# Decoder layer: grouped self-attention, quantised cross-attention, expert feed-forward

A Trainium2 kernel in raw Bass, and a series of changes to it. Each change is traced through the code, then its result is given.

The first phase walks eight 128-token tiles through a software pipeline in which, at step s, each engine queue works on several tiles at once: projection for tile s, scores for s - 1, softmax for s - 2, values for s - 3, the first norm for s - 4, cross-attention for s - 5 and the second norm for s - 6. Before the loop settles, step -1 sums and splits the weights into high and low parts, so that each projection product is taken as three matmuls. Tiles rotate through two or three buffers (`o_sb`, `o_tok`, `pg`, `res`), with DRAM scratch tensors used to change layouts, and the second phase reads `x2_dram` and `w2_dram` for the feed-forward. Within each phase, ordering between queues and DMAs comes from counting semaphores: compute producers increment once per tile, block or part of a tile, DMAs by 16, and a consumer or slot re-user waits for the matching count or for one that implies it.

## The inputs

The reference program's inputs, by name, type and shape:

~~~text
x: float32 [2, 512, 1024]
ctx_4096: float32 [2, 1024, 1024]
L0_attn_Wq: float32 [1024, 32, 32]
L0_attn_bq: float32 [32, 32]
L0_attn_Wk: float32 [1024, 32, 8]
L0_attn_bk: float32 [32, 8]
L0_attn_Wv: float32 [1024, 32, 8]
L0_attn_bv: float32 [32, 8]
L0_xattn_x1_scale: float32 [1]
L0_xattn_x1_zp: float32 [1]
L0_xattn_x2_scale: float32 [1]
L0_xattn_x2_zp: float32 [1]
L0_ffn_gate_w: float32 [1024, 8]
L0_ffn_up_w: float32 [1024, 2048]
L0_ffn_down_w: float32 [2048, 1024]
L0_ffn_fc1_w: float32 [1024, 512]
L0_ffn_fc2_w: float32 [512, 1024]
L0_ffn_expert_w: float32 [512, 512]
L0_ffn_ln_gamma: float32 [1024]
L0_ffn_ln_beta: float32 [1024]
~~~

## The kernel

This version passes the check below. Parts that the changes do not touch are left out, as marked.

~~~python
from contextlib import ExitStack
import concourse.bass as bass
from concourse import mybir
F32 = mybir.dt.float32
F32R = mybir.dt.float32r
BF16 = mybir.dt.bfloat16
ALU = mybir.AluOpType
ACT = mybir.ActivationFunctionType
AX = mybir.AxisListType
P = 128
BATCH, SEQ, EMB = 2, 512, 1024
TOKENS = BATCH * SEQ
TILES = TOKENS // P
HEADS, GROUPS = 32, 8
REP = HEADS // GROUPS
HD = EMB // HEADS
GD = GROUPS * HD
QKV = 3 * GD
KT = EMB // P
CTX = 1024
HID, LAT, EXPERTS = 2048, 512, 8
BANK = 512
NH = EMB // BANK
NG = P // 16
JQ = 4
TQ = 4
BT = SEQ // P
EPS = 1e-5
QMAX, QMID = 255.0, 128.0
MAGIC = 1.5 * 2.0 ** 23
def split_products(stationary, moving):
    (s_hi, s_lo), (m_hi, m_lo) = stationary, moving
    return ((s_hi, m_hi), (s_hi, m_lo), (s_lo, m_hi))
def attention_and_cross(nc, so, args, qkv_dram, o_dram, x2_dram, w2_dram):
    w_hi, w_lo, bias, ident = so["w_hi"], so["w_lo"], so["bias"], so["ident"]
    maskj, maskt, qp = so["maskj"], so["maskt"], so["quant"]
    CK = CTX // P
    XR = 3
    MT = LAT // P
    with ExitStack() as ctx:
        sb = lambda name, shape, dt: ctx.enter_context(nc.sbuf_tensor(name, shape, dt))
        ps = lambda name, shape, dt: ctx.enter_context(nc.psum_tensor(name, shape, dt))
        sem = lambda name: ctx.enter_context(nc.semaphore(name))
        x_sb = sb("x_sb", [P, 2, EMB], F32)
        xT_hi, xT_lo = sb("xT_hi", [P, 2, KT, P], F32R), sb("xT_lo", [P, 2, KT, P], F32R)
        qkv_sb = sb("qkv_sb", [P, 2, 3, GD], F32)
        pg = sb("pg", [P, 2, 3, NG, HD], F32)
        q_bd, k_bd = sb("q_bd", [P, 2, NG, JQ, HD], F32), sb("k_bd", [P, 2, NG, TQ, HD], F32)
# ... lines 49 to 52 left out
        s_rec = sb("s_rec", [P, 2, NG * TQ], F32)
        o_sb = sb("o_sb", [P, 2, NG, HD], F32)
        o_tok = sb("o_tok", [P, 2, GD], F32)
        res = sb("res", [P, XR, EMB], F32)
        y_sb = sb("y_sb", [P, EMB], F32)
        q1 = sb("q1", [P, 2, EMB], BF16)
# ... lines 59 to 70 left out
        flat = lambda a: a.rearrange("p a n c -> p (a n c)")
        wq_slots = [res[:, i] for i in range(XR)] + [x[:, i].rearrange("p n j d -> p (n j d)") for x in (q_bd, k_bd, v_bd) for i in range(2)]
        wkv_slots = [x[:, i * 2 * GD:(i + 1) * 2 * GD] for x, slots in ((flat(smT[:]), 4), (pg[:].rearrange("p a c n d -> p (a c n d)"), 3), (flat(vT[:]), 1))
                     for i in range(slots)]
# ... lines 75 to 77 left out
        bq_raw = sm[:, 1].rearrange("p a e -> p (a e)")
        bkv_raw = flat(o_sb[:])
        exT_hi, exT_lo = [x[:].rearrange("p a k c -> p (a k c)").rearrange("p (m l) -> p m l", m=MT) for x in (xT_hi, xT_lo)]
        fc2_hi, fc2_lo = [w[:].rearrange("p k c -> p (k c)")[:, 0:MT * EMB].rearrange("p (m n) -> p m n", m=MT) for w in (w_hi, w_lo)]
# ... lines 82 to 88 left out
        pg_in = [sem("pg_in0"), sem("pg_in1")]
        o_in = [sem("o_in0"), sem("o_in1")]
        res_in = [sem(f"res_in{i}") for i in range(XR)]
        qkv_st = [sem("qkv_st0"), sem("qkv_st1")]
        o_st = [sem("o_st0"), sem("o_st1")]
        x2_st = [sem(f"x2_st{i}") for i in range(XR)]
        names = """xT_ready xT_hi_done xT_lo_done qkv_ready qkv_evac q_bd_done k_bd_done vT_done v_bd_done
            scores_ready max_done sub_done exp_done sum_done rec_done norm_done smT_done av_ready o_part o_done
            pre_done st1_done mv1_done ve1_done rstd1_done x1_done relu_done magic_done q1_done q1T_ready q1T_done
            xa_ready xa_add rowterm_done x2pre_done st2_done mv2_done ve2_done rstd2_done x2_done
            c_relu c_magic c_done col_ready col_done xa_evac x1col_done
            wq_summed w_hi_done w_lo_done ident_zero ident_done consts_done masks_done bias_done quant_done quant2_done
            exT_ready exT_hi_done exT_lo_done fc2_hi_done fc2_lo_done w2_ready w2_evac""".split()
        S = {n: sem(n) for n in names}
# ... lines 103 to 109 left out
        c_tiles = args["ctx"].rearrange("b (k p) e -> (b k) p e", p=P)
        by_group = lambda d, t: d[t * P:(t + 1) * P, :].rearrange("(n a) (g d) -> (a g) n d", n=NG, g=GROUPS)
        @block.sync
        def _(sp):
            def load_x(t):
                if t >= 2:
                    sp.wait_ge(S["xT_ready"], t - 1)
                sp.dma_start(x_sb[:, t % 2], x_tiles[t]).then_inc(x_in[t % 2], 16)
            def load_ctx(c):
                if c >= 2:
                    sp.wait_ge(S["c_done"], c - 1)
                sp.dma_start(c_sb[:, c % 2], c_tiles[c]).then_inc(c_in[c % 2], 16)
            wq = args["Wq"].rearrange("(k p) d h -> k p (d h)", p=P)
            wk = args["Wk"].rearrange("(k p) d h -> k p (d h)", p=P)
            wv = args["Wv"].rearrange("(k p) d h -> k p (d h)", p=P)
            def load_w(k):
                sp.dma_start(wq_raw(k), wq[k]).then_inc(wraw_in[k], 16)
                sp.dma_start(wkv_raw(k)[:, 0:GD], wk[k]).then_inc(wraw_in[k], 16)
                sp.dma_start(wkv_raw(k)[:, GD:2 * GD], wv[k]).then_inc(wraw_in[k], 16)
            load_x(0)
            load_w(0)
            load_w(1)
            row = lambda a: a.rearrange("d h -> (d h)").partition_broadcast(P)
            sp.dma_start(bq_raw, row(args["bq"])).then_inc(bias_in, 16)
            sp.dma_start(bkv_raw[:, 0:GD], row(args["bk"])).then_inc(bias_in, 16)
            sp.dma_start(bkv_raw[:, GD:2 * GD], row(args["bv"])).then_inc(bias_in, 16)
            for i, name in enumerate(("x1_scale", "x1_zp", "x2_scale", "x2_zp")):
                sp.dma_start(qp[:, i:i + 1], args[name].partition_broadcast(P)).then_inc(quant_in, 16)
            for k in range(2, KT):
                load_w(k)
                if k == 4:
                    load_x(1)
            for s in range(TILES + 7):
                if in_range(s):
                    if s + 2 < TILES:
                        load_x(s + 2)
                    load_ctx(2 * s)
                    load_ctx(2 * s + 1)
                if in_range(s - 6):
                    t = s - 6
                    sp.wait_ge(S["x2_done"], t + 1)
                    sp.dma_start(x2_dram[t * P:(t + 1) * P, :], res[:, t % XR]).then_inc(x2_st[t % XR], 16)
                if in_range(s - 3):
                    t = s - 3
                    sp.wait_ge(S["o_done"], t + 1)
                    sp.dma_start(by_group(o_dram, t), o_sb[:, t % 2]).then_inc(o_st[t % 2], 16)
                    if t >= XR:
                        sp.wait_ge(x2_st[t % XR], 16 * (t // XR))
                    else:
                        sp.wait_ge(S["w_lo_done"], KT)
                    sp.dma_start(res[:, t % XR], x_tiles[t]).then_inc(res_in[t % XR], 16)
                    sp.wait_ge(o_st[t % 2], 16 * (t // 2 + 1))
                    if t >= 2:
                        sp.wait_ge(S["pre_done"], t - 1)
                    sp.dma_start(o_tok[:, t % 2], o_dram[t * P:(t + 1) * P, :]).then_inc(o_in[t % 2], 16)
                if in_range(s):
                    sp.wait_ge(S["qkv_evac"], s + 1)
                    sp.dma_start(qkv_dram[:, s * P:(s + 1) * P, :].rearrange("c t x -> t c x"),
                                 qkv_sb[:, s % 2]).then_inc(qkv_st[s % 2], 16)
                    sp.wait_ge(qkv_st[s % 2], 16 * (s // 2 + 1))
                    if s >= 2:
                        sp.wait_ge(S["q_bd_done"], s - 1)
                        sp.wait_ge(S["k_bd_done"], s - 1)
                        sp.wait_ge(S["vT_done"], s - 1)
                    for c in range(3):
                        sp.dma_start(pg[:, s % 2, c], by_group(qkv_dram[c], s)).then_inc(pg_in[s % 2], 16)
                if s == TILES:
                    sp.wait_ge(S["scores_ready"], TILES - 1)
                    for l in range(MT):
                        sp.dma_start(ex_raw[l], args["expert_w"][l * P:(l + 1) * P, :]).then_inc(ex_in, 16)
                    sp.wait_ge(S["xT_ready"], TILES)
                    sp.wait_ge(S["c_done"], BATCH * CK)
                    for m in range(MT):
                        sp.dma_start(fc2_raw[m], args["fc2_w"][m * P:(m + 1) * P, :]).then_inc(fc2_in[m], 16)
                if s == TILES + 5:
                    for l in range(MT):
                        sp.wait_ge(S["w2_evac"], NH * (l + 1))
                        sp.dma_start(w2_dram[l * P:(l + 1) * P, :], w2_sb[l]).then_inc(w2_stored, 16)
            sp.wait_ge(w2_stored, 16 * MT)
            for i in range(XR):
                sp.wait_ge(x2_st[i], 16 * len(range(i, TILES, XR)))
        @block.tensor
        def _(pe):
            def transpose_x(t):
                pe.wait_ge(x_in[t % 2], 16 * (t // 2 + 1))
                if t >= 1:
                    pe.wait_ge(S["xT_lo_done"], t)
                if in_range(t - 6):
                    pe.wait_ge(S["q1T_done"], t - 5)
                for k in range(KT):
                    mm = pe.transpose(tr_ps[:, k], x_sb[:, t % 2, k * P:(k + 1) * P], ident[:])
                mm.then_inc(S["xT_ready"], 1)
            def project(t):
                pe.wait_ge(S["xT_lo_done"], t + 1)
                if t >= 1:
                    pe.wait_ge(S["qkv_evac"], t)
                for k in range(KT):
                    if t == 0:
                        pe.wait_ge(S["w_lo_done"], k + 1)
                    st = [x[:, t % 2, k] for x in (xT_hi, xT_lo)]
                    for i in range(3):
                        for c0, c1 in ((0, BANK), (BANK, QKV)):
                            s, v = split_products(st, [w[:, k, c0:c1] for w in (w_hi, w_lo)])[i]
                            mm = pe.matmul(qkv_ps[:, c0:c1], s, v, start=(k == 0 and i == 0), stop=(k == KT - 1 and i == 2))
                mm.then_inc(S["qkv_ready"], 1)
            def scores(t):
# ... lines 216 to 219 left out
                for n in range(NG):
                    mm = pe.matmul(sc_ps[:, n * TQ:(n + 1) * TQ, :], q_bd[:, t % 2, n], k_bd[:, t % 2, n], start=True, stop=True)
                mm.then_inc(S["scores_ready"], 1)
            def values(t):
                pe.wait_ge(S["smT_done"], t + 1)
                pe.wait_ge(S["v_bd_done"], t + 1)
                if t >= 3:
                    pe.wait_ge(S["xa_evac"], t - 2)
                for n in range(NG):
                    mm = pe.matmul(av_ps[:, n], v_bd[:, t % 2, n], smT[:, t % 2, n], start=True, stop=True)
                mm.then_inc(S["av_ready"], 1)
            def transpose_q1(t):
                pe.wait_ge(S["q1_done"], t + 1)
                pe.wait_ge(S["xT_lo_done"], min(t + 6, TILES))
                if t >= 1:
                    pe.wait_ge(S["q1T_done"], t)
                for k in range(KT):
                    mm = pe.transpose(q1T_ps[:, k], q1[:, t % 2, k * P:(k + 1) * P], so["ident_bf"][:])
                mm.then_inc(S["q1T_ready"], 1)
            def cross(t):
# ... lines 240 to 242 left out
                if t + 3 <= TILES:
                    pe.wait_ge(S["o_done"], t + 3)
                else:
                    pe.wait_ge(S["o_done"], TILES)
                if t >= 1:
                    pe.wait_ge(S["xa_evac"], t)
# ... lines 249 to 260 left out
            def transpose_expert(m):
                pe.wait_ge(ex_in, 16 * MT)
                pe.wait_ge(S["exT_lo_done"] if m else S["qkv_evac"], m if m else TILES)
                for l in range(MT):
                    mm = pe.transpose(qkv_ps[:, l * P:(l + 1) * P], ex_raw[l][:, m * P:(m + 1) * P], ident[:])
                mm.then_inc(S["exT_ready"], 1)
# ... lines 267 to 269 left out
                pe.wait_ge(S["fc2_lo_done"], MT)
                if q >= 2:
                    pe.wait_ge(S["w2_evac"], q - 1)
                for m in range(MT):
                    st = [e[:, m, l * P:(l + 1) * P] for e in (exT_hi, exT_lo)]
                    mv = [f[:, m, n * BANK:(n + 1) * BANK] for f in (fc2_hi, fc2_lo)]
                    for i, (a, b) in enumerate(split_products(st, mv)):
                        mm = pe.matmul(qkv_ps[:, n * BANK:(n + 1) * BANK], a, b, start=(m == 0 and i == 0), stop=(m == MT - 1 and i == 2))
                mm.then_inc(S["w2_ready"], 1)
            pe.wait_ge(S["ident_done"], 1)
            pe.wait_ge(S["masks_done"], 3)
            pe.wait_ge(S["consts_done"], 1)
            for s in steps:
                if in_range(s - 5):
                    transpose_q1(s - 5)
                if in_range(s):
                    project(s)
                if in_range(s + 1):
                    transpose_x(s + 1)
                if in_range(s - 3):
                    values(s - 3)
                if in_range(s - 1):
                    scores(s - 1)
                if in_range(s - 5):
                    cross(s - 5)
                if s == TILES:
                    for m in range(MT):
                        transpose_expert(m)
                if TILES < s <= TILES + 4:
                    w2_product(2 * (s - TILES - 1))
                    w2_product(2 * (s - TILES - 1) + 1)
        @block.scalar
        def _(act):
            def softmax_exp(t):
                act.wait_ge(S["sub_done"], t + 1)
                act.activation(sm[:, t % 2], sm[:, t % 2], ACT.Exp, scale=float(HD) ** -0.5).then_inc(S["exp_done"], 1)
            def query_diagonal(t):
                act.wait_ge(pg_in[t % 2], 48 * (t // 2 + 1))
                if t >= 2:
                    act.wait_ge(S["scores_ready"], t - 1)
                for j in range(JQ):
                    ins = act.activation(q_bd[:, t % 2, :, j, :], pg[:, t % 2, 0], ACT.Copy, scale=maskj[:, j:j + 1])
                ins.then_inc(S["q_bd_done"], 1)
            def q1T_out(t):
                act.wait_ge(S["q1T_ready"], t + 1)
                if t >= 2:
                    act.wait_ge(S["xa_ready"], t - 1)
                act.activation(q1T[:, t % 2], q1T_ps, ACT.Copy).then_inc(S["q1T_done"], 1)
            def quantise_a(t):
                act.wait_ge(S["x1_done"], t + 1)
                if t >= 1:
                    act.wait_ge(S["q1_done"], t)
                act.activation(y_sb[:], res[:, t % XR], ACT.Relu, bias=qp[:, 1:2], scale=qp[:, 4:5]).then_inc(S["relu_done"], 1)
            def quantise_b(t):
                act.wait_ge(S["magic_done"], t + 1)
                if t >= 2:
                    act.wait_ge(S["q1T_ready"], t - 1)
                act.activation(q1[:, t % 2], y_sb[:], ACT.Identity, bias=so["unmagic"][:], accum_out=rowsum[:, t % 4:t % 4 + 1]).then_inc(S["q1_done"], 1)
            def xT_hi_out(t):
                act.wait_ge(S["xT_ready"], t + 1)
                if t >= 2:
                    act.wait_ge(S["qkv_ready"], t - 1)
                act.activation(xT_hi[:, t % 2], tr_ps[:], ACT.Copy).then_inc(S["xT_hi_done"], 1)
            def ctx_a(c):
                act.wait_ge(c_in[c % 2], 16 * (c // 2 + 1))
                act.activation(c_sb[:, c % 2], c_sb[:, c % 2], ACT.Relu, bias=qp[:, 3:4], scale=qp[:, 5:6]).then_inc(S["c_relu"], 1)
            def ctx_b(c):
                act.wait_ge(S["c_magic"], c + 1)
                act.activation(q2[:, c // CK, c % CK], c_sb[:, c % 2], ACT.Identity, bias=so["unmagic"][:]).then_inc(S["c_done"], 1)
            def split_w(k):
                act.wait_ge(S["wq_summed"], k + 1)
                act.activation(w_hi[:, k, 0:GD], wq_sum(k), ACT.Copy)
                act.activation(w_hi[:, k, GD:QKV].rearrange("p (c g d) -> p c g d", c=2, g=GROUPS),
                               wkv_raw(k).rearrange("p (c d g) -> p c g d", c=2, g=GROUPS),
                               ACT.Copy).then_inc(S["w_hi_done"], 1)
# ... lines 345 to 353 left out
                    act.wait_ge(S["qkv_ready"], TILES)
                act.activation(exT_hi[:, m], qkv_ps[:, 0:BANK], ACT.Copy).then_inc(S["exT_hi_done"], 1)
                act.wait_ge(fc2_in[m], 16)
                act.activation(fc2_hi[:, m], fc2_raw[m], ACT.Copy).then_inc(S["fc2_hi_done"], 1)
            def w2_out(q):
                act.wait_ge(S["w2_ready"], q + 1)
                if q == 0:
                    act.wait_ge(S["fc2_lo_done"], MT)
                act.activation(w2_sb[q // NH][:, (q % NH) * BANK:(q % NH + 1) * BANK], qkv_ps[:, (q % NH) * BANK:(q % NH + 1) * BANK],
                               ACT.Copy).then_inc(S["w2_evac"], 1)
            act.wait_ge(S["masks_done"], 3)
            act.wait_ge(S["consts_done"], 1)
            for s in steps:
                if in_range(s - 2):
                    softmax_exp(s - 2)
                if in_range(s - 5):
                    q1T_out(s - 5)
                if in_range(s - 1):
                    query_diagonal(s - 1)
                if in_range(s):
                    if s == 0:
                        act.wait_ge(S["quant2_done"], 1)
                    ctx_a(2 * s)
                if in_range(s - 4):
                    quantise_a(s - 4)
                if in_range(s):
                    ctx_b(2 * s)
                    ctx_a(2 * s + 1)
                if in_range(s - 4):
                    quantise_b(s - 4)
                if in_range(s + 1):
                    xT_hi_out(s + 1)
                if in_range(s):
                    ctx_b(2 * s + 1)
                if s == -1:
                    for k in range(KT):
                        split_w(k)
                if in_range(s - 5):
                    cross_out(s - 5)
                if s == TILES:
                    for m in range(MT):
                        w2_operands(m)
                if TILES < s <= TILES + 4:
                    w2_out(2 * (s - TILES - 1))
                    w2_out(2 * (s - TILES - 1) + 1)
        @block.vector
        def _(dve):
            def stats(t, first, st_done, mv_done):
                slot = t % 2 + (0 if first else 2)
                for n in range(NH):
                    ins = dve.bn_stats(stat[:, slot, n], res[:, t % XR, n * BANK:(n + 1) * BANK])
                ins.then_inc(st_done, 1)
                dve.wait_ge(st_done, t + 1)
                dve.bn_aggr(mv[:, slot], stat[:, slot].rearrange("p n s -> p (n s)")).then_inc(mv_done, 1)
            def normalise(t, first, rstd_done, done):
                slot = t % 2 + (0 if first else 2)
                dve.wait_ge(rstd_done, t + 1)
                dve.tensor_scalar(res[:, t % XR], res[:, t % XR], mv[:, slot, 0:1], rstd[:, slot:slot + 1],
                                  ALU.subtract, ALU.mult).then_inc(done, 1)
            def cross_residual(t):
                dve.wait_ge(S["xa_evac"], t + 1)
                dve.wait_ge(S["x1col_done"], t + 1)
                dve.tensor_tensor(res[:, t % XR], res[:, t % XR], xa_out[:], ALU.add).then_inc(S["x2pre_done"], 1)
                dve.wait_ge(S["x2pre_done"], t + 1)
                stats(t, False, S["st2_done"], S["mv2_done"])
            def softmax_max(t):
                dve.wait_ge(S["scores_ready"], t + 1)
                dve.tensor_reduce(s_max[:, t % 2], sc_ps[:], AX.X, ALU.max).then_inc(S["max_done"], 1)
                dve.wait_ge(S["max_done"], t + 1)
                if t >= 2:
                    dve.wait_ge(S["smT_done"], t - 1)
                dve.tensor_tensor(sm[:, t % 2], sc_ps[:], s_max[:, t % 2].unsqueeze(2).to_broadcast([P, NG * TQ, HD]),
                                  ALU.subtract).then_inc(S["sub_done"], 1)
            def values_transpose(t):
                dve.wait_ge(pg_in[t % 2], 48 * (t // 2 + 1))
                if t >= 2:
                    dve.wait_ge(S["v_bd_done"], t - 1)
                dve.transpose(vT[:, t % 2].rearrange("p n c -> p (n c)"), pg[:, t % 2, 2].rearrange("p n c -> p (n c)")).then_inc(S["vT_done"], 1)
            def collect(t):
                dve.wait_ge(S["av_ready"], t + 1)
                if t >= 2:
                    dve.wait_ge(o_st[t % 2], 16 * (t // 2))
                dve.tensor_scalar(o_sb[:, t % 2], av_ps[:, :, 0, :], maskt[:, 0:1], None, ALU.mult).then_inc(S["o_part"], 1)
                for q in range(1, TQ):
                    dve.wait_ge(S["o_part"], (TQ - 1) * t + q)
                    ins = dve.scalar_tensor_tensor(out=o_sb[:, t % 2], in0=av_ps[:, :, q, :], scalar=maskt[:, q:q + 1],
                                                   in1=o_sb[:, t % 2], op0=ALU.mult, op1=ALU.add)
                    ins.then_inc(S["o_part"] if q < TQ - 1 else S["o_done"], 1)
            def first_stats(t):
                dve.wait_ge(S["pre_done"], t + 1)
                stats(t, True, S["st1_done"], S["mv1_done"])
            def prepare(k):
                dve.wait_ge(wraw_in[k], 48)
                if k >= 4:
                    dve.wait_ge(S["w_lo_done"], k - 3)
                dve.tensor_reduce(wq_sum(k).rearrange("p (g d) -> p g d", g=GROUPS),
                                  wq_raw(k).rearrange("p (d g r) -> p g d r", g=GROUPS, r=REP),
                                  AX.X, ALU.add).then_inc(S["wq_summed"], 1)
            def prepare_lo(k):
                dve.wait_ge(S["w_hi_done"], k + 1)
                dve.wait_ge(S["wq_summed"], k + 1)
                dve.tensor_tensor(w_lo[:, k, 0:GD], wq_sum(k), w_hi[:, k, 0:GD].bitcast(F32), ALU.subtract)
                dve.tensor_tensor(w_lo[:, k, GD:QKV].rearrange("p (c g d) -> p c g d", c=2, g=GROUPS),
                                  wkv_raw(k).rearrange("p (c d g) -> p c g d", c=2, g=GROUPS),
                                  w_hi[:, k, GD:QKV].bitcast(F32).rearrange("p (c g d) -> p c g d", c=2, g=GROUPS),
                                  ALU.subtract).then_inc(S["w_lo_done"], 1)
            def constants():
                dve.wait_ge(S["ident_done"], 1)
                dve.tensor_reduce(maskj[:], ident[:].rearrange("p (j r) -> p j r", j=JQ), AX.X, ALU.add).then_inc(S["masks_done"], 1)
                dve.tensor_reduce(maskt[:], ident[:].rearrange("p (j t g) -> p t j g", j=JQ, t=TQ), AX.XY, ALU.add).then_inc(S["masks_done"], 1)
                dve.tensor_copy(so["ident_bf"][:], ident[:]).then_inc(S["masks_done"], 1)
            def biases():
# ... lines 466 to 481 left out
            def w2_operands(m):
                dve.wait_ge(S["exT_hi_done"], m + 1)
                dve.tensor_tensor(exT_lo[:, m], qkv_ps[:, 0:BANK], exT_hi[:, m].bitcast(F32), ALU.subtract).then_inc(S["exT_lo_done"], 1)
                dve.wait_ge(S["fc2_hi_done"], m + 1)
                dve.tensor_tensor(fc2_lo[:, m], fc2_raw[m], fc2_hi[:, m].bitcast(F32), ALU.subtract).then_inc(S["fc2_lo_done"], 1)
            def column_term(b):
                dve.wait_ge(S["col_ready"], b + 1)
                if b:
                    dve.wait_ge(S["x1col_done"], b * BT)
                dve.tensor_scalar(col[:], xa_ps[:], qp[:, 9:10], qp[:, 11:12], ALU.add, ALU.mult).then_inc(S["col_done"], 1)
            def softmax_sum(t):
                dve.wait_ge(S["exp_done"], t + 1)
                dve.tensor_reduce(s_sum[:, t % 2], sm[:, t % 2], AX.X, ALU.add).then_inc(S["sum_done"], 1)
                dve.wait_ge(S["sum_done"], t + 1)
                dve.reciprocal(s_rec[:, t % 2], s_sum[:, t % 2]).then_inc(S["rec_done"], 1)
            def magic(t):
                dve.wait_ge(S["relu_done"], t + 1)
                dve.tensor_scalar(y_sb[:], y_sb[:], QMAX, MAGIC, ALU.min, ALU.add).then_inc(S["magic_done"], 1)
            def ctx_magic(c):
                dve.wait_ge(S["c_relu"], c + 1)
                dve.tensor_scalar(c_sb[:, c % 2], c_sb[:, c % 2], QMAX, MAGIC, ALU.min, ALU.add).then_inc(S["c_magic"], 1)
            def qkv_out(t):
                dve.wait_ge(S["qkv_ready"], t + 1)
                if t >= 2:
                    dve.wait_ge(qkv_st[t % 2], 16 * (t // 2))
                dve.tensor_tensor(qkv_sb[:, t % 2].rearrange("p c x -> p (c x)"), qkv_ps[:, 0:QKV], bias[:], ALU.add).then_inc(S["qkv_evac"], 1)
            def xT_lo_out(t):
                dve.wait_ge(S["xT_hi_done"], t + 1)
                dve.tensor_tensor(xT_lo[:, t % 2], tr_ps[:], xT_hi[:, t % 2].bitcast(F32), ALU.subtract).then_inc(S["xT_lo_done"], 1)
            def softmax_transpose(t):
                dve.wait_ge(S["norm_done"], t + 1)
                if t >= 2:
                    dve.wait_ge(S["av_ready"], t - 1)
                dve.transpose(smT[:, t % 2].rearrange("p n c -> p (n c)"), sm[:, t % 2].rearrange("p n c -> p (n c)")).then_inc(S["smT_done"], 1)
            constants()
            for s in steps:
                if in_range(s - 2):
                    softmax_max(s - 2)
                if in_range(s - 6):
                    cross_residual(s - 6)
                if in_range(s - 1):
                    values_transpose(s - 1)
                if in_range(s - 2):
                    softmax_sum(s - 2)
                if in_range(s - 4):
                    first_stats(s - 4)
                if in_range(s - 6):
                    normalise(s - 6, False, S["rstd2_done"], S["x2_done"])
                if in_range(s):
                    ctx_magic(2 * s)
                if in_range(s - 4):
                    normalise(s - 4, True, S["rstd1_done"], S["x1_done"])
                    magic(s - 4)
                if in_range(s - 2):
                    softmax_transpose(s - 2)
                if in_range(s):
                    if s == 0:
                        dve.wait_ge(S["bias_done"], 1)
                    qkv_out(s)
                    ctx_magic(2 * s + 1)
                if in_range(s - 3):
                    collect(s - 3)
                if in_range(s + 1):
                    xT_lo_out(s + 1)
                if s == -1:
                    for k in range(KT + 1):
                        if k < KT:
                            prepare(k)
                        if k:
                            prepare_lo(k - 1)
                        if k == 2:
                            quant_constants()
                            biases()
                if in_range(s - 5) and (s - 5) % BT == 0:
                    column_term((s - 5) // BT)
                if s == TILES:
                    for m in range(MT):
                        w2_operands(m)
        @block.gpsimd
        def _(pool):
            def values_diagonal(t):
                pool.wait_ge(S["vT_done"], t + 1)
                if t >= 2:
                    pool.wait_ge(S["av_ready"], t - 1)
                for j in range(JQ):
                    ins = pool.tensor_scalar(v_bd[:, t % 2, :, j, :], vT[:, t % 2], maskj[:, j:j + 1], 1.0, ALU.mult, ALU.mult)
                ins.then_inc(S["v_bd_done"], 1)
            def inverse_deviation(t, first, mv_done, ve_done, rstd_done):
                slot = t % 2 + (0 if first else 2)
                pool.wait_ge(mv_done, t + 1)
                pool.tensor_scalar(veps[:, slot:slot + 1], mv[:, slot, 1:2], EPS, 1.0, ALU.add, ALU.mult).then_inc(ve_done, 1)
                pool.wait_ge(ve_done, t + 1)
                pool.tensor_tensor(rstd[:, slot:slot + 1], veps[:, slot:slot + 1], so["neg_half"][:], ALU.pow).then_inc(rstd_done, 1)
            def softmax_scale(t):
                pool.wait_ge(S["rec_done"], t + 1)
                pool.tensor_tensor(sm[:, t % 2], sm[:, t % 2], s_rec[:, t % 2].unsqueeze(2).to_broadcast([P, NG * TQ, HD]),
                                   ALU.mult).then_inc(S["norm_done"], 1)
            def row_term(t):
                pool.wait_ge(S["q1_done"], t + 1)
                pool.tensor_scalar(rowterm[:, t % 4:t % 4 + 1], rowsum[:, t % 4:t % 4 + 1], qp[:, 10:11], 1.0, ALU.mult, ALU.mult).then_inc(S["rowterm_done"], 1)
            def keys_diagonal(t):
                pool.wait_ge(pg_in[t % 2], 48 * (t // 2 + 1))
                if t >= 2:
                    pool.wait_ge(S["scores_ready"], t - 1)
                for q in range(TQ):
                    ins = pool.tensor_scalar(k_bd[:, t % 2, :, q, :], pg[:, t % 2, 1], maskt[:, q:q + 1], 1.0, ALU.mult, ALU.mult)
                ins.then_inc(S["k_bd_done"], 1)
            def residual(t):
                pool.wait_ge(res_in[t % XR], 16 * (t // XR + 1))
                pool.wait_ge(o_in[t % 2], 16 * (t // 2 + 1))
                x = res[:, t % XR].rearrange("p (d g r) -> p d g r", g=GROUPS, r=REP)
                o = o_tok[:, t % 2].rearrange("p (g d) -> p d g", g=GROUPS).unsqueeze(3).to_broadcast([P, HD, GROUPS, REP])
                pool.tensor_tensor(x, x, o, ALU.add).then_inc(S["pre_done"], 1)
            def add_column_term(t):
                if t % BT == 0:
                    pool.wait_ge(S["col_done"], t // BT + 1)
                pool.wait_ge(S["relu_done"], t + 1)
                pool.tensor_tensor(res[:, t % XR], res[:, t % XR], col[:], ALU.add).then_inc(S["x1col_done"], 1)
            pool.memset(ident[:], 0.0).then_inc(S["ident_zero"], 1)
            pool.wait_ge(S["ident_zero"], 1)
            pool.affine_select(out=ident[:], in_=ident[:], compare_op=ALU.not_equal, fill=1.0, base=0,
                               pattern=[[-1, P]], channel_multiplier=1).then_inc(S["ident_done"], 1)
            pool.memset(so["ones_bf"][:], 1.0)
            pool.memset(so["neg_half"][:], -0.5)
            pool.memset(so["unmagic"][:], -(MAGIC + QMID)).then_inc(S["consts_done"], 1)
            pool.wait_ge(S["consts_done"], 1)
            pool.wait_ge(S["masks_done"], 3)
            pool.wait_ge(S["quant2_done"], 1)
            for s in steps:
                if in_range(s - 4):
                    residual(s - 4)
                if in_range(s - 1):
                    keys_diagonal(s - 1)
                if in_range(s - 6):
                    inverse_deviation(s - 6, False, S["mv2_done"], S["ve2_done"], S["rstd2_done"])
                if in_range(s - 4):
                    inverse_deviation(s - 4, True, S["mv1_done"], S["ve1_done"], S["rstd1_done"])
                if in_range(s - 2):
                    softmax_scale(s - 2)
                if in_range(s - 1):
                    values_diagonal(s - 1)
                if in_range(s - 5):
                    row_term(s - 5)
                    add_column_term(s - 5)
KH = HID // P
KL = LAT // P
KD = KH + KL
WT = KH + KL
def feed_forward(nc, so, args, x2_dram, w2_dram, out):
    ident = so["ident"]
    with ExitStack() as ctx:
        sb = lambda name, shape, dt: ctx.enter_context(nc.sbuf_tensor(name, shape, dt))
        ps = lambda name, shape, dt: ctx.enter_context(nc.psum_tensor(name, shape, dt))
        sem = lambda name: ctx.enter_context(nc.semaphore(name))
        XS = 4
        DH = 4
        tail = lambda b, n: DH if (b, n) == (BATCH - 1, NH - 1) else DH // 2
        used_before = lambda j: sum(KD - tail(i // NH, i % NH) for i in range(j))
        XO = KD - DH - KT
# ... lines 641 to 673 left out
        S = {n: sem("f_" + n) for n in names}
# ... lines 675 to 677 left out
        NB = NH * KD
        @block.sync
        def _(sp):
            def load_xk(b, k):
                i = b * KT + k
                if i >= XS:
                    sp.wait_ge(S["x2T_ready"], i - XS + 1)
                src = x2_dram[b * SEQ:(b + 1) * SEQ, k * P:(k + 1) * P].rearrange("(t p) c -> p t c", p=P)
                sp.dma_start(xk[:, i % XS], src).then_inc(xk_in[i % XS], 16)
            def load_u(b, m):
                i = b * WT + m
                if i >= 2:
                    sp.wait_ge(S["u_lo_done"], i - 1)
                sp.dma_start(u_raw[:, i % 2], u_src[0][m] if m < KH else u_src[1][m - KH]).then_inc(u_in[i % 2], 16)
# ... lines 692 to 720 left out
        def _(pe):
# ... lines 722 to 744 left out
            def spread_r(b):
                for t in range(BT):
                    pe.wait_ge(S["rdiag_done"], b * BT + t + 1)
                    mm = pe.matmul(t_ps[:, 1, t * P:(t + 1) * P], ones[:], r_diag[:, t], start=True, stop=True)
                mm.then_inc(S["rT_ready"], 1)
            def first_product(i, slot):
# ... lines 751 to 835 left out
            def latent_hi(b, m):
                act.wait_ge(S["lat_scaled"], b * KL + m + 1)
                act.activation(h_hi[:, KH + m], act_sb[:, m % 2], ACT.Copy).then_inc(S["h_hi_done"], 1)
# ... lines 839 to 843 left out
            def spread_out(b):
                act.wait_ge(S["rT_ready"], b + 1)
                act.wait_ge(S["logits_ready"], b + 1)
                act.activation(rT[:], t_ps[:, 1], ACT.Copy).then_inc(S["rT_done"], 1)
            def final_norm(i):
                act.wait_ge(S["rsB_done"], i + 1)
                act.activation(ffn[:, i % BT], ffn[:, i % BT], ACT.Identity, bias=nbias[:, i % BT:i % BT + 1],
                               scale=rstd[:, 1, i % BT:i % BT + 1]).then_inc(S["out_done"], 1)
# ... lines 852 to 897 left out
            def x2T_lo_out(b, k):
                i = b * KT + k
                dve.wait_ge(S["x2T_hi_done"], i + 1)
                dve.tensor_tensor(x2T_lo[:, k], t_ps[:, i % 2], x2T_hi[:, k].bitcast(F32), ALU.subtract).then_inc(S["x2T_lo_done"], 1)
            def split_u(i, slot):
                dve.wait_ge(S["u_hi_done"], i + 1)
                dve.tensor_tensor(u_lo[:, slot], u_raw[:, slot], u_hi[:, slot].bitcast(F32), ALU.subtract).then_inc(S["u_lo_done"], 1)
# ... lines 905 to 928 left out
            def half_stats(i, n):
                dve.wait_ge(S["acc_evac"], (i // BT * NH + n) * BT + i % BT + 1)
                dve.bn_stats(stat[:, 0, i % BT, n], ffn[:, i % BT, n * BANK:(n + 1) * BANK]).then_inc(S["stA_done"], 1)
            def row_stats(i):
                dve.wait_ge(S["stA_done"], NH * (i // BT) * BT + BT + i % BT + 1)
                dve.bn_aggr(mv[:, 0, i % BT], stat[:, 0, i % BT].rearrange("p n s -> p (n s)")).then_inc(S["mvA_done"], 1)
# ... lines 935 to 952 left out
            def last_norm(i):
                t = i % BT
                dve.wait_ge(S["rsB_done"], i + 1)
                dve.tensor_scalar(ffn[:, t], ffn[:, t], mv[:, 1, t, 0:1], rstd[:, 1, t:t + 1], ALU.subtract, ALU.mult).then_inc(S["out_done"], 1)
# ... lines 957 to 1012 left out
        def _(pool):
            def load_x2(i):
                if i == 0:
                    pool.wait_ge(S["x2T_ready"], BATCH * KT)
                if i >= BT:
                    pool.wait_ge(S["res_done"], i - BT + 1)
                pool.dma_start(x2b[i % BT], x2_dram[i * P:(i + 1) * P, :]).then_inc(x2r_in[i % BT], 16)
            def add_beta(i):
                pool.wait_ge(x2r_in[i % BT], 16 * (i // BT + 1))
                pool.tensor_tensor(x2b[i % BT], x2b[i % BT], beta[:], ALU.add).then_inc(S["x2b_done"], 1)
            def inverse_deviation(i, which, x):
                t = i % BT
                pool.wait_ge(S[f"mv{x}_done"], i + 1)
                pool.tensor_scalar(veps[:, which, t:t + 1], mv[:, which, t, 1:2], EPS, 1.0, ALU.add, ALU.mult).then_inc(S[f"ve{x}_done"], 1)
                pool.wait_ge(S[f"ve{x}_done"], i + 1)
                ins = pool.tensor_tensor(rstd[:, which, t:t + 1], veps[:, which, t:t + 1], so["neg_half"][:], ALU.pow)
                if x == "B" and i >= TILES - BT:
                    ins.then_inc(S["pow_done"], 1)
                    pool.wait_ge(S["pow_done"], i - (TILES - BT) + 1)
                    ins = pool.tensor_scalar(nbias[:, t:t + 1], mv[:, 1, t, 0:1], rstd[:, 1, t:t + 1], -1.0, ALU.mult, ALU.mult)
                ins.then_inc(S[f"rs{x}_done"], 1)
            def store(i):
                pool.wait_ge(S["out_done"], i + 1)
                pool.dma_start(out_rows[i * P:(i + 1) * P, :], ffn[:, i % BT]).then_inc(out_st, 16)
            pool.wait_ge(const_in, 32)
            for b in range(BATCH):
# ... lines 1039 to 1043 left out
                for t in range(BT):
                    i = b * BT + t
                    inverse_deviation(i, 0, "A")
                    inverse_deviation(i, 1, "B")
                    if b + 1 < BATCH:
                        store(i)
# ... lines 1050 to 1057 left out
def decoder(nc, args, out):
    qkv_dram = nc.dram_tensor("qkv_scratch", [3, TOKENS, GD], F32, kind="Internal").ap()
    o_dram = nc.dram_tensor("o_scratch", [TOKENS, GD], F32, kind="Internal").ap()
    x2_dram = nc.dram_tensor("x2_scratch", [TOKENS, EMB], F32, kind="Internal").ap()
    w2_dram = nc.dram_tensor("w2_scratch", [LAT, EMB], F32, kind="Internal").ap()
    with ExitStack() as ctx:
        sb = lambda name, shape, dt: ctx.enter_context(nc.sbuf_tensor(name, shape, dt))
# ... lines 1065 to 1074 left out
        with ExitStack() as inner:
            sbi = lambda name, shape, dt: inner.enter_context(nc.sbuf_tensor(name, shape, dt))
            so["w_hi"] = sbi("w_hi", [P, KT, QKV], F32R)
            so["w_lo"] = sbi("w_lo", [P, KT, QKV], F32R)
            so["bias"] = sbi("bias", [P, QKV], F32)
            attention_and_cross(nc, so, args, qkv_dram, o_dram, x2_dram, w2_dram)
        feed_forward(nc, so, args, x2_dram, w2_dram, out)
_INS = {"x": "x", "ctx_4096": "ctx", "L0_attn_Wq": "Wq", "L0_attn_bq": "bq", "L0_attn_Wk": "Wk", "L0_attn_bk": "bk",
        "L0_attn_Wv": "Wv", "L0_attn_bv": "bv", "L0_xattn_x1_scale": "x1_scale", "L0_xattn_x1_zp": "x1_zp",
# ... lines 1084 to 1086 left out
def kernel(**inputs):
# ... lines 1088 to 1090 left out
    from concourse.bass_utils import run_bass_kernel_spmd as _run
    nc = _bacc.Bacc("TRN2", target_bir_lowering=False, num_devices=1)
    arrays, args = {}, {}
    for name, short in _INS.items():
        a = _np.ascontiguousarray(inputs[name])
        arrays[f"in_{name}_dram"] = a
        args[short] = nc.dram_tensor(f"in_{name}_dram", a.shape, _mybir.dt.from_np(a.dtype), kind="ExternalInput").ap()
    out = nc.dram_tensor("out_0_dram", (BATCH, SEQ, EMB), _mybir.dt.float32, kind="ExternalOutput").ap()
# ... lines 1099 to 1102 left out
~~~

## The check

Each version is built for the chip and then run in the instruction-level simulator with its race detector on. The run must end, and the outputs must be finite and agree with the reference within bounds. A version can fail by a data race (a PSUM bank conflict among them), a semaphore race, a deadlock, NaN or inf, wrong values, a read of memory that it has not written, or a refusal by the build. The simulator fills memory that was never written with NaN and refuses most reads of bytes that still belong to an earlier tile.

## Change 1, to the kernel above

~~~diff
--- before.py
+++ after.py
@@ -129,17 +129,21 @@
             load_x(0)
             load_w(0)
             load_w(1)
+            load_w(2)
             row = lambda a: a.rearrange("d h -> (d h)").partition_broadcast(P)
             sp.dma_start(bq_raw, row(args["bq"])).then_inc(bias_in, 16)
             sp.dma_start(bkv_raw[:, 0:GD], row(args["bk"])).then_inc(bias_in, 16)
             sp.dma_start(bkv_raw[:, GD:2 * GD], row(args["bv"])).then_inc(bias_in, 16)
             for i, name in enumerate(("x1_scale", "x1_zp", "x2_scale", "x2_zp")):
                 sp.dma_start(qp[:, i:i + 1], args[name].partition_broadcast(P)).then_inc(quant_in, 16)
-            for k in range(2, KT):
+            for k in range(3, KT):
                 load_w(k)
-                if k == 4:
-                    load_x(1)
+            load_x(1)
             for s in range(TILES + 7):
+                if in_range(s - 6):
+                    t = s - 6
+                    sp.wait_ge(S["x2_done"], t + 1)
+                    sp.dma_start(x2_dram[t * P:(t + 1) * P, :], res[:, t % XR]).then_inc(x2_st[t % XR], 16)
                 if in_range(s):
                     if s + 2 < TILES:
                         load_x(s + 2)
~~~

The change issues `load_w(2)` before the bias loads and `load_x(1)` after the last weight load, and adds a store of `res` to `x2_dram` at the head of sync steps 6 to 13. Two things are to be checked: whether the added `x2_done` wait can be met without the loads queued behind it, and whether the `x2_st` thresholds cover every store reading a `res` slot before its reload.

At step s = 6 the sync queue now opens with a wait for `x2_done` at 1. `normalise(s - 6, False, S["rstd2_done"], S["x2_done"])` raises it, ahead of `ctx_magic(2 * s)` on the vector queue. The one scalar call of that step it depends on, `softmax_exp(s - 2)`, stands ahead of `ctx_a(2 * s)`. No `load_x` is due, since 8 is not below `TILES`. The `load_ctx` calls behind the wait are not needed, and it is met.

The old block still follows in the same step. Its wait for `x2_done` at 1 is already true, so it starts a second store of `res[:, t % XR]` into rows 0 to 127 of `x2_dram`. Nothing between the two stores waits on `x2_st[0]`, and the Trainium skill's DMA page says that sharing a queue does not order two DMAs. The two writes race.

Both carry the same bytes, so that overlap alone would not harm a chip. There is a second fault: the stores add 32, while the reload for t = 3 waits for `16 * (t // XR)` = 16. It is queued behind both stores, so the write pair is met first.

Verdict: it fails with a data race.

Result: the version failed with a data race.

~~~text
RaceCondition: Single-core race (core 0)
WRITE(x2_scratch) without proper synchronization with prior op WRITE(x2_scratch) that updates x2_st0 to 16, but this WRITE only waited on x2_st0 >= 0. Both are SDMA packets (numbered per (queue, engine) ring, over the whole run, in the order their producers registered them): prior is packets on HWDGE queue of SP (qSPDynamicHW) engines 0,1,2,3,4,5,6,7,8,9,10,11,12,13,14,15 (#84 on engine 0); current is packets on HWDGE queue of SP (qSPDynamicHW) engines 0,1,2,3,4,5,6,7,8,9,10,11,12,13,14,15 (#87 on engine 0): same ring (engine 0), but no packet from #84 up to (not including) #87 carries DMB or  [cut]
[cut]
~~~

## Change 2, to the kernel above

~~~diff
--- before.py
+++ after.py
@@ -149,23 +149,18 @@
                     t = s - 6
                     sp.wait_ge(S["x2_done"], t + 1)
                     sp.dma_start(x2_dram[t * P:(t + 1) * P, :], res[:, t % XR]).then_inc(x2_st[t % XR], 16)
+                if in_range(s):
+                    sp.wait_ge(S["qkv_evac"], s + 1)
+                    sp.dma_start(qkv_dram[:, s * P:(s + 1) * P, :].rearrange("c t x -> t c x"),
+                                 qkv_sb[:, s % 2]).then_inc(qkv_st[s % 2], 16)
                 if in_range(s - 3):
                     t = s - 3
-                    sp.wait_ge(S["o_done"], t + 1)
-                    sp.dma_start(by_group(o_dram, t), o_sb[:, t % 2]).then_inc(o_st[t % 2], 16)
                     if t >= XR:
                         sp.wait_ge(x2_st[t % XR], 16 * (t // XR))
                     else:
                         sp.wait_ge(S["w_lo_done"], KT)
                     sp.dma_start(res[:, t % XR], x_tiles[t]).then_inc(res_in[t % XR], 16)
-                    sp.wait_ge(o_st[t % 2], 16 * (t // 2 + 1))
-                    if t >= 2:
-                        sp.wait_ge(S["pre_done"], t - 1)
-                    sp.dma_start(o_tok[:, t % 2], o_dram[t * P:(t + 1) * P, :]).then_inc(o_in[t % 2], 16)
                 if in_range(s):
-                    sp.wait_ge(S["qkv_evac"], s + 1)
-                    sp.dma_start(qkv_dram[:, s * P:(s + 1) * P, :].rearrange("c t x -> t c x"),
-                                 qkv_sb[:, s % 2]).then_inc(qkv_st[s % 2], 16)
                     sp.wait_ge(qkv_st[s % 2], 16 * (s // 2 + 1))
                     if s >= 2:
                         sp.wait_ge(S["q_bd_done"], s - 1)
@@ -303,6 +298,14 @@
             def softmax_exp(t):
                 act.wait_ge(S["sub_done"], t + 1)
                 act.activation(sm[:, t % 2], sm[:, t % 2], ACT.Exp, scale=float(HD) ** -0.5).then_inc(S["exp_done"], 1)
+            def store_o(t):
+                act.wait_ge(S["o_done"], t + 1)
+                act.dma_start(by_group(o_dram, t), o_sb[:, t % 2]).then_inc(o_st[t % 2], 16)
+            def load_o(t):
+                act.wait_ge(o_st[t % 2], 16 * (t // 2 + 1))
+                if t >= 2:
+                    act.wait_ge(S["pre_done"], t - 1)
+                act.dma_start(o_tok[:, t % 2], o_dram[t * P:(t + 1) * P, :]).then_inc(o_in[t % 2], 16)
             def query_diagonal(t):
                 act.wait_ge(pg_in[t % 2], 48 * (t // 2 + 1))
                 if t >= 2:
@@ -368,12 +371,14 @@
                     softmax_exp(s - 2)
                 if in_range(s - 5):
                     q1T_out(s - 5)
-                if in_range(s - 1):
-                    query_diagonal(s - 1)
+                if in_range(s - 4):
+                    load_o(s - 4)
                 if in_range(s):
                     if s == 0:
                         act.wait_ge(S["quant2_done"], 1)
                     ctx_a(2 * s)
+                if in_range(s - 1):
+                    query_diagonal(s - 1)
                 if in_range(s - 4):
                     quantise_a(s - 4)
                 if in_range(s):
@@ -385,6 +390,8 @@
                     xT_hi_out(s + 1)
                 if in_range(s):
                     ctx_b(2 * s + 1)
+                if in_range(s - 3):
+                    store_o(s - 3)
                 if s == -1:
                     for k in range(KT):
                         split_w(k)
@@ -519,12 +526,12 @@
                     softmax_max(s - 2)
                 if in_range(s - 6):
                     cross_residual(s - 6)
-                if in_range(s - 1):
-                    values_transpose(s - 1)
                 if in_range(s - 2):
                     softmax_sum(s - 2)
                 if in_range(s - 4):
                     first_stats(s - 4)
+                if in_range(s - 1):
+                    values_transpose(s - 1)
                 if in_range(s - 6):
                     normalise(s - 6, False, S["rstd2_done"], S["x2_done"])
                 if in_range(s):
@@ -610,15 +617,14 @@
             for s in steps:
                 if in_range(s - 4):
                     residual(s - 4)
+                if in_range(s - 6):
+                    inverse_deviation(s - 6, False, S["mv2_done"], S["ve2_done"], S["rstd2_done"])
+                if in_range(s - 2):
+                    softmax_scale(s - 2)
+                if in_range(s - 4):
+                    inverse_deviation(s - 4, True, S["mv1_done"], S["ve1_done"], S["rstd1_done"])
                 if in_range(s - 1):
                     keys_diagonal(s - 1)
-                if in_range(s - 6):
-                    inverse_deviation(s - 6, False, S["mv2_done"], S["ve2_done"], S["rstd2_done"])
-                if in_range(s - 4):
-                    inverse_deviation(s - 4, True, S["mv1_done"], S["ve1_done"], S["rstd1_done"])
-                if in_range(s - 2):
-                    softmax_scale(s - 2)
-                if in_range(s - 1):
                     values_diagonal(s - 1)
                 if in_range(s - 5):
                     row_term(s - 5)
~~~

The change moves the `o_dram` store and load from the sync queue to the scalar queue as `store_o` and `load_o`, and reorders work on the sync, scalar, vector and gpsimd queues. Two things are to be checked: whether each wait in `store_o` and `load_o` can be met without later scalar work, and whether `o_st`, `pre_done` and `o_in` order every access to `o_sb`, `o_dram` and `o_tok`.

`store_o(t)` stands in scalar step t + 3 and waits for `o_done` at t + 1, raised by `collect(t)` in vector step t + 3. Ahead of `collect`, the vector queue needs `exp_done`, `c_relu` and `relu_done`, and `transpose_x`, ahead of `values` on the tensor queue, needs `q1T_done`; `softmax_exp`, `q1T_out`, both `ctx_a` calls and `quantise_a` stand ahead of `store_o`. `load_o(t)`, in step t + 4, needs the store of the previous step and `pre_done` at t - 1, from `residual(t - 2)` two gpsimd steps back. Ahead of it, `softmax_exp` needs only `softmax_max`, first on the vector queue, and `q1T_out` needs `transpose_q1`, first on the tensor queue. Neither wait needs later scalar work.

`collect(t)` waits for `o_st` at `16 * (t // 2)` before rewriting `o_sb`, so the store of t - 2 has landed before store t can start. One transfer per semaphore is then in flight, the condition under which the Trainium skill's DMA page lets a full count mean landed data. `load_o(t)` reads its `o_dram` rows after `16 * (t // 2 + 1)`. It overwrites `o_tok` after `residual(t - 2)`, which itself awaited `o_in`.

Verdict: it passes the check.

Result: the version passed the check.

## Change 3, on top of change 2

~~~diff
--- before.py
+++ after.py
@@ -538,6 +538,9 @@
                     ctx_magic(2 * s)
                 if in_range(s - 4):
                     normalise(s - 4, True, S["rstd1_done"], S["x1_done"])
+                if in_range(s):
+                    ctx_magic(2 * s + 1)
+                if in_range(s - 4):
                     magic(s - 4)
                 if in_range(s - 2):
                     softmax_transpose(s - 2)
@@ -545,7 +548,6 @@
                     if s == 0:
                         dve.wait_ge(S["bias_done"], 1)
                     qkv_out(s)
-                    ctx_magic(2 * s + 1)
                 if in_range(s - 3):
                     collect(s - 3)
                 if in_range(s + 1):
@@ -617,14 +619,15 @@
             for s in steps:
                 if in_range(s - 4):
                     residual(s - 4)
+                if in_range(s - 1):
+                    keys_diagonal(s - 1)
                 if in_range(s - 6):
                     inverse_deviation(s - 6, False, S["mv2_done"], S["ve2_done"], S["rstd2_done"])
+                if in_range(s - 4):
+                    inverse_deviation(s - 4, True, S["mv1_done"], S["ve1_done"], S["rstd1_done"])
                 if in_range(s - 2):
                     softmax_scale(s - 2)
-                if in_range(s - 4):
-                    inverse_deviation(s - 4, True, S["mv1_done"], S["ve1_done"], S["rstd1_done"])
                 if in_range(s - 1):
-                    keys_diagonal(s - 1)
                     values_diagonal(s - 1)
                 if in_range(s - 5):
                     row_term(s - 5)
~~~

The change moves `ctx_magic(2 * s + 1)` ahead of `magic(s - 4)` on the vector queue, and reorders `keys_diagonal`, `inverse_deviation` and `softmax_scale` on gpsimd. Two things are to be checked: whether `ctx_a(2 * s + 1)` can raise `c_relu` without needing `magic_done` for tile `s - 4`, and whether the gpsimd order delivers `rstd2_done`, `rstd1_done` and `norm_done` without a circular wait with the vector queue.

In step s the scalar queue runs `quantise_a(s - 4)`, `ctx_b(2 * s)`, `ctx_a(2 * s + 1)` and then `quantise_b(s - 4)`. `magic_done` is awaited in `quantise_b`, behind the odd `ctx_a`. `quantise_a` needs `x1_done` at s - 3 from `normalise(s - 4, True, S["rstd1_done"], S["x1_done"])`, and `ctx_b` needs `c_magic` at 2s + 1 from `ctx_magic(2 * s)`. Both stand ahead of the moved call. `load_ctx(2 * s + 1)` waits for `c_done` at 2s, a count from scalar step s - 1. So `c_relu` reaches 2s + 2 while `magic(s - 4)` is still pending.

On gpsimd `residual(s - 4)` comes first and raises the `pre_done` that `first_stats` awaits. `keys_diagonal(s - 1)` needs `pg_in` and `scores_ready` at s - 2, both from earlier steps. The next three calls need `mv2_done`, `mv1_done` and `rec_done`. `cross_residual`, `first_stats` and `softmax_sum` raise these ahead of either `normalise`, taking nothing but `pre_done` from this gpsimd step. The vector queue then awaits `rstd2_done`, `rstd1_done` and `norm_done` in the order gpsimd delivers them, so no circle forms.

Verdict: it passes the check.

Result: the version passed the check.
